# A change to a kernel

A Trainium2 kernel in raw Bass. Each change is traced through the code before it is run; then its result is given, and at the end why.

## The inputs

From the reference program:

~~~python
kernel_name = 'mk_conv_seq_d2_conv_nhwc256_r4_d6868b'
~~~

The reference program's inputs, by name, type and shape:

~~~text
x: float32 [1, 64, 64, 64]
L0_conv_sin_i: float32 [1, 64, 16]
L0_conv_cos_i: float32 [1, 64, 16]
L0_conv_sin_j: float32 [1, 64, 16]
L0_conv_cos_j: float32 [1, 64, 16]
L0_conv_gia: float32 [64]
L0_conv_bia: float32 [64]
L0_conv_gib: float32 [64]
L0_conv_bib: float32 [64]
L0_conv_Wq_i: float32 [64, 64]
L0_conv_Wkv_i: float32 [64, 128]
L0_conv_Wo_i: float32 [64, 64]
L0_conv_bo_i: float32 [64]
L0_conv_gja: float32 [64]
L0_conv_bja: float32 [64]
L0_conv_gjb: float32 [64]
L0_conv_bjb: float32 [64]
L0_conv_Wq_j: float32 [64, 64]
L0_conv_Wkv_j: float32 [64, 128]
L0_conv_Wo_j: float32 [64, 64]
L0_conv_bo_j: float32 [64]
L1_conv_ln1_w: float32 [64]
L1_conv_ln1_b: float32 [64]
L1_conv_in_proj_w: float32 [328, 64]
L1_conv_conv_w: float32 [192, 4]
L1_conv_conv_b: float32 [192]
L1_conv_dt_bias: float32 [8]
L1_conv_A_log: float32 [8]
L1_conv_D_param: float32 [8]
L1_conv_ssm_norm_w: float32 [128]
L1_conv_out_proj_w: float32 [64, 128]
L1_conv_ff_g: float32 [64]
L1_conv_ff_v: float32 [64, 64]
L1_conv_ff_b: float32 [64]
L1_conv_ln2_w: float32 [64]
L1_conv_ln2_b: float32 [64]
L1_conv_fc1_g: float32 [64]
L1_conv_fc1_v: float32 [64, 64]
L1_conv_fc1_b: float32 [64]
L1_conv_fc2_g: float32 [64]
L1_conv_fc2_v: float32 [64, 64]
L1_conv_fc2_b: float32 [64]
~~~

## The kernel

This version passes the check below. Parts that the changes do not touch are left out, as marked.

~~~python
from contextlib import ExitStack
import numpy as np
import concourse.bass as bass
from concourse import mybir
F32 = mybir.dt.float32
ALU = mybir.AluOpType
ACT = mybir.ActivationFunctionType
AX = mybir.AxisListType.X
P = 128
GRID = 64
DIM = 64
HEADS, HD = 4, 16
SSM_H, SSM_P, STATE = 8, 16, 32
INNER = SSM_H * SSM_P
LN_EPS = 1e-5
TILES = GRID // 2
CT = 8
CHUNKS = TILES // CT
CW = CT * GRID
ATT_CHUNKS = 2 * CHUNKS
UNITS = 2 * ATT_CHUNKS
ATT_STEPS = 25
CONSTS = dict(ident=P, half_ident=P, swap_sign=1, head_mask=2, v_mask=2 * HD, tri=GRID, tri_quarter=GRID,
              later=P, ident2=GRID, mean_bd=P, sp_mask=2)
PARAMS = dict(wqkv_j=5 * DIM, cos_j=GRID, sin_j=GRID, wqkv_i=3 * DIM, wo_j=P, wo_i=P, v_wide_j=P, v_wide_i=P,
# ... lines 26 to 28 left out
COLS = dict(ga_j=1, ba_j=1, gb_j=1, bb_j=1, ga_i=1, ba_i=1, gb_i=1, bb_i=1, bo_j=1, bo_i=1, ln1_w=1,
            ln1_b=1, ln2_w=1, ln2_b=1, ff_g=1, ff_b=1, fc1_g=1, fc1_b=1, fc2_g=1, fc2_b=1, conv_bbc=1)
def offsets(widths):
    at, out = 0, {}
    for name, w in widths.items():
        out[name] = (at, at + w)
        at += w
    return out, at
FOLD_STEP = 9
WEIGHTS = (dict(q=0, qs=1, k=2, ks=3, v=4), dict(q=0, k=1, v=2))
BIASES = (0, 5)
XT_STEP = (14, 16, 18, 19)
UT_STEP = (16, 18, 20, 21)
XP_STEP = (18, 18, 19, 19, 20, 20, 21, 21)
def attention_uses():
    steps = {-1: ([("xr", 0), ("k", 0), ("q", 0), ("v", 0)], [], [])}
    for n in range(ATT_STEPS):
        g, odd = divmod(n, 2)
        if n == 0:
            a, b, c = [("xr", 1), ("k", 1), ("q", 1)], [], []
        elif n == 1:
            a, b, c = [], [], [("xr", 2), ("k", 2)]
        elif n == 2:
            a, b, c = [], [("q", 2)], [("v", 1), ("xr", 3)]
        elif n == 3:
            a, b, c = [], [("k", 3)], [("bo", 0)]
        elif odd:
            a, b, c = [("wo", g - 2)] if g - 2 < ATT_CHUNKS - 1 else [], [("k", g + 2)], []
        else:
            a, b, c = [("wo", g - 2)] if g - 2 == ATT_CHUNKS - 1 else [], [("q", g + 1)], [("v", g)]
        a, b, c = ([(kind, k) for kind, k in uses if 0 <= k < ATT_CHUNKS] for uses in (a, b, c))
        if n == FOLD_STEP:
            c.append(("fold", 0))
        c += [("ut", q) for q in range(CHUNKS) if UT_STEP[q] == n]
        c += [("xt", q) for q in range(CHUNKS) if XT_STEP[q] == n]
        c += [("xp", k) for k, at in enumerate(XP_STEP) if at == n]
        steps[n] = (a, b, c)
    return steps
GROUPS = ((0, 8), (8, 16), (16, 24), (24, 28), (28, 32))
SQUARE_STEP = (20, 22, 27, 31, 33)
PROJ_STEP = (22, 24, 29, 32, 34)
NORM_STEP = (25, 27, 32, 35, 37)
MLP_STEPS = ((28, 29, 30), (28, 30, 31), (36, 37, 38), (37, 38, 39), (38, 39, 40))
TAIL_STEP = 33
SSM_STEPS = 41
LAPS = 3
SOFTPLUS_STEP = 8
DT_STEP = 22
DT_PARTS = ((0, 2 * len(XP_STEP)), (2 * len(XP_STEP), TILES))
def ssm_uses():
    before = [("bc", 0), ("z0", 0), ("z1", 0)]
    steps = {m: [] for m in range(SSM_STEPS)}
    for m in range(TILES // 2 - len(XP_STEP)):
        steps[m].append(("xp", len(XP_STEP) + m))
    for c in range(1, CHUNKS):
        steps[CT * (c - 1) + 2].append(("bc", c))
        steps[CT * (c - 1) + 4].append(("z0", c))
        steps[CT * (c - 1) + 5].append(("z1", c))
    for o in range(len(GROUPS)):
        steps[PROJ_STEP[o]] += [("ms", o), ("op", o)]
        steps[PROJ_STEP[o] + 1].append(("yo", o))
    for o in range(len(GROUPS)):
        for kind, at in zip(("f1", "f2", "fo"), MLP_STEPS[o]):
            steps[at].append((kind, o))
        steps[NORM_STEP[o]].append(("ht", o))
    return before, steps
def ring_plan(order, tail_at, scan_at):
    side, before, held, turn = [], [], [None, None, None], 0
    for r, use in enumerate(order[:tail_at + 2]):
        kind = use[0]
        if use in (("q", 0), ("k", 1)):
            banks = ()
        elif kind in ("k", "q", "v"):
            banks = (0, 1)
        elif kind in ("xr", "wo", "fold", "bo"):
            banks = (2,)
        else:
            banks = (turn % (3 if r < scan_at else 2),)
            turn = banks[0] + 1
        side.append(banks[0] if banks else 0)
        before.append([u for u in dict.fromkeys(held[b] for b in banks) if u])
        for b in banks:
            held[b] = use
    return side, before, held[2]
def build(nc, x, consts, params, cols, out):
    co, n_consts = offsets(CONSTS)
    po, n_params = offsets(PARAMS)
    lo, n_cols = offsets(COLS)
    att_slots = attention_uses()
    att_steps = {n: [use for slot in att_slots[n] for use in slot] for n in att_slots}
    ssm_before, ssm_steps = ssm_uses()
    order = [u for n in sorted(att_steps) for u in att_steps[n]] + ssm_before \
        + [u for m in range(SSM_STEPS) for u in ssm_steps[m]]
    ring_at = {use: r for r, use in enumerate(order)}
    tail_at = ring_at[next(u for m in range(TAIL_STEP, SSM_STEPS) for u in ssm_steps[m])]
    ring_side, ring_before, third_held = ring_plan(order, tail_at, ring_at[ssm_before[0]])
    x_v = x.rearrange("o (u t i) j c -> t i j (o u) c", t=2, i=2)
    x_rows = x.rearrange("o i (h j) c -> h (o i) (j c)", h=2)
    out_v = out.rearrange("o (u t i) j c -> t i j (o u) c", t=2, i=2)
    with ExitStack() as ctx:
        def sb(name, shape, where=ctx):
            return where.enter_context(nc.sbuf_tensor(name, shape, F32))
        def sem(name):
            return ctx.enter_context(nc.semaphore(name))
        ring = ctx.enter_context(nc.psum_tensor("ring", [P, 3 * CW], F32))
        score = ctx.enter_context(nc.psum_tensor("score", [P, 2 * CW], F32))
        p_turn = ctx.enter_context(nc.psum_tensor("p_turn", [P, 2 * CW], F32))
        oz = ctx.enter_context(nc.psum_tensor("oz", [P, CW], F32))
        RING = [ring[:, CW * b:CW * b + CW] for b in range(3)]
        SCORE, PT = ([t[:, CW * b:CW * b + CW] for b in range(2)] for t in (score, p_turn))
        OUT, OUT_Z = oz[:, 0:CW // 2], oz[:, CW // 2:CW]
        DEC, YT = (SCORE[0], SCORE[1], oz[:, :]), PT
        GB = (RING[2][:, 0:4 * GRID], RING[2][:, 4 * GRID:8 * GRID])
        def bank_of(r):
            tail = (RING[ring_side[tail_at]], RING[ring_side[tail_at + 1]]) + DEC
            return RING[ring_side[r]] if r < tail_at else tail[(r - tail_at) % len(tail)]
        c_sb = sb("c_sb", [P, n_consts])
        p_sb = sb("p_sb", [P, n_params])
        l_sb = sb("l_sb", [P, n_cols])
        def cst(name):
            return c_sb[:, co[name][0]:co[name][1]]
        def par(name):
            return p_sb[:, po[name][0]:po[name][1]]
        def col(name, a=0, b=P):
            return l_sb[a:b, lo[name][0]:lo[name][1]]
# ... lines 154 to 189 left out
        v_bd = sb("v_bd", [P, 2, CT * HEADS, 2 * HD], att)
# ... lines 191 to 256 left out
        xn_ready = sem("xn_ready")
# ... lines 258 to 267 left out
        rotated = sem("rotated")
# ... lines 269 to 332 left out
        def filled(eng, use):
            r = ring_at[use]
            eng.wait_ge(ring_filled, r + 1)
            return bank_of(r)
        def drained(eng, use):
            kind, g = use
            signal, count = {
                "xr": (xn_ready, g + 1), "v": (v_ready, 2 * g + 2), "k": (rotated, 4 * g + 2), "q": (rotated, 4 * g + 4),
                "bo": (bo_ready, 2), "wo": (wo_biased, g + 1),
                "xt": (x1_ready, g + 1), "ut": (u2_ready, g + 1), "bc": (bc_biased, g + 1),
                "z0": (z_ready, 2 * g + 1), "z1": (z_ready, 2 * g + 2), "xp": (dtv_ready, g + 1),
                "ms": (rms_logged, g + 1), "op": (y_normed, g + 1), "yo": (z1_ready, g + 1),
                "ht": (h_ready, g + 1), "f1": (f1_ready, g + 1), "f2": (f2_ready, g + 1),
                "fo": (o_added, g + 1), "fold": (w_out_ready, 1)}[kind]
            eng.wait_ge(signal, count)
        def ln_tiles(m):
            if m >= 2 * CHUNKS:
                return GROUPS[m - 2 * CHUNKS]
            return CT * (m % CHUNKS), CT * (m % CHUNKS) + CT
        def x_rows_of(a):
            return back[:, 4 * a:4 * a + 4, :].rearrange("p u n -> p (u n)")
        def x_tiles(first, end):
            return x_tok[:, first // 2:end // 2, :].rearrange("p u n -> p (u n)")
        def in_chunk(o):
            return slice(GRID * (GROUPS[o][0] % CT), GRID * (GROUPS[o][0] % CT + GROUPS[o][1] - GROUPS[o][0]))
        def side(o):
            return min(o, 1) if o != 2 else 0
        def tiled(ap):
            return ap.rearrange("p (t j) -> p t j", j=GRID)
        def x_of(layer, q):
            return x_tok[:, 4 * q:4 * q + 4, :].rearrange("p u n -> p (u n)")
        def groups(ap):
            return ap.rearrange("p (a c) -> p a c", c=DIM)
        def xn_cols(d, c, r, a):
            rows = slice(64 * r, 64 * r + 64)
            if d == 0:
                return xn_j[rows, 4 * c + 2 * a:4 * c + 2 * a + 2, :, :].rearrange("p k m i -> p (k m i)")
            return xn_i[rows, 16 * c:16 * c + 16, :].rearrange("p (w a m) k -> p a w (m k)", a=2, m=2)[:, a]
        def pair_of(use):
            return {("q", 0): score, ("k", 1): p_turn}.get(use, ring)
        def middle(use):
            return pair_of(use)[:, CW // 2:3 * CW // 2]
        def half_of(use, r):
            return pair_of(use)[:, CW // 2 * (r + 1):CW // 2 * (r + 2)]
        def outer_half(use, r):
            return pair_of(use)[:, 3 * CW // 2 * r:3 * CW // 2 * r + CW // 2]
        def outer(use):
            return pair_of(use)[:, 0:2 * CW].rearrange("p (x n) -> p x n", x=4)[:, 0:4:3, :]
        def weight(ap, d, name):
            return ap[:, DIM * WEIGHTS[d][name]:DIM * WEIGHTS[d][name] + DIM]
        def bias_at(d, name):
            at = BIASES[d] + WEIGHTS[d][name]
            return b_att[:, at:at + 1]
        def in_order(d, ap):
            if d == 0:
                return ap
            return ap.rearrange("p (s r j) -> p r s j", r=2, j=GRID // 2)
        def as_made(d, ap):
            if d == 0:
                return ap
            return ap.rearrange("p (r s j) -> p r s j", r=2, j=GRID // 2)
        def table_of(d, ap):
            return wide(ap) if d == 0 else ap.rearrange("p (t j) -> p t j", j=GRID)
        def wide(ap, n=CT):
            return ap.unsqueeze(1).broadcast_to([ap.shape[0], n, ap.shape[1]])
        def deep(ap, n):
            return ap.unsqueeze(2).broadcast_to([ap.shape[0], ap.shape[1], n])
        HALVES = [(tau, ip) for tau in range(2) for ip in range(2)]
        def part_of(tile, q, tau, ip):
            return tile[64 * tau:64 * tau + 64, 4 * q:4 * q + 4, DIM * ip:DIM * ip + DIM]
        def store(eng, o, tau):
            first, end = GROUPS[o]
            for ip in range(2):
                eng.dma_start(out_v[tau, ip, :, first // 2:end // 2],
                              x_tok[64 * tau:64 * tau + 64, first // 2:end // 2, DIM * ip:DIM * ip + DIM]).then_inc(out_done, 16)
# ... lines 408 to 417 left out
            def swap(g, slot):
                sp.wait_ge(rotated, 4 * g + 2 * slot + 2)
                sp.wait_ge((k_added, q_ready)[slot], g)
                for odd in range(2):
                    sp.dma_start(rot_swap[odd:P:2, slot, :], rot_sin[1 - odd:P:2, slot, :]).then_inc((k_swapped, q_swapped)[slot], 16)
            def tokens(q):
                for tau, ip in HALVES:
                    sp.dma_start(part_of(x_tok, q, tau, ip), x_v[tau, ip, :, 4 * q:4 * q + 4]).then_inc(x_in, 16)
# ... lines 426 to 451 left out
        def _(pe):
            def mm(dst, lhsT, rhs, start=True, stop=True):
                return pe.matmul(dst, lhsT, rhs, start=start, stop=stop, skip_group_check=True)
            def turn(dst, src, n=4):
                for k in range(n):
                    last = pe.transpose(dst[:, P * k:P * k + P], src[:, P * k:P * k + P], cst("ident"))
                return last
            def blank(n, cols):
                for _ in range(n):
                    mm(PT[1][:, 0:cols], y_t[:, 1, 3, 0:P], y_t[:, 1, 3, 0:cols])
# ... lines 462 to 481 left out
            def take(use):
                r = ring_at[use]
                tail = 2 + len(DEC)
                if r >= tail_at + tail:
                    drained(pe, order[r - tail])
                elif r >= tail_at + 2:
                    pe.wait_ge(dec_exped, TILES)
                else:
                    for held in ring_before[r]:
                        drained(pe, held)
                return bank_of(r)
            def att_use(use):
# ... lines 494 to 499 left out
                if kind in ("q", "k", "v"):
                    pe.wait_ge(w_scaled, 2 * d + 2)
                    if d == 0:
                        pe.wait_ge(xn_ready, c + 1)
                    else:
                        pe.wait_ge(xi_ready, CHUNKS)
                if kind in ("q", "k"):
                    for r in range(2):
                        for a in range(2):
                            last = mm(half_of(use, r)[64 * a:64 * a + 64, :], weight(w_att[d][64 * r:64 * r + 64, :], d, kind),
                                      xn_cols(d, c, r, a))
                    if g == 0:
                        for r in range(2):
                            for a in range(2):
                                last = mm(outer_half(use, r)[64 * a:64 * a + 64, :],
                                          weight(w_att[d][64 * r:64 * r + 64, :], d, kind + "s"), xn_cols(d, c, r, a))
                elif kind == "v" and d == 0:
                    for k in range(2):
                        for a in range(2):
                            for u in range(2):
                                last = mm(half_of(use, u)[:, DIM * (2 * k + a):DIM * (2 * k + a) + DIM],
                                          xn_cols(0, c, u, a)[:, P * k:P * k + P], weight(w_att[d][64 * u:64 * u + 64, :], d, "v"))
                elif kind == "v":
                    for u in range(2):
                        for k in range(2):
                            for a in range(2):
                                for m in range(2):
                                    for r in range(2):
                                        row = 64 * m + 32 * r
                                        last = mm(half_of(use, u)[row:row + 32, DIM * (2 * k + a):DIM * (2 * k + a) + DIM],
                                                  xn_i[64 * r:64 * r + 64, 16 * c + 8 * u + 4 * k + 2 * a + m, :],
                                                  weight(w_att[d][64 * r:64 * r + 64, :], d, "v"))
                elif kind == "xr":
                    pe.wait_ge(ln_done, g + 1)
                    last = turn(dst, xhat[:, g % 2, :])
                elif kind == "bo":
                    pe.wait_ge(mid_in, 16)
                    pe.wait_ge(bias_here, 2)
                    for d in range(2):
                        at = BIASES[d] + WEIGHTS[d]["v"]
                        last = mm(dst[:, d:d + 1], par("wo_" + "ji"[d]), b_att[:, at:at + 1])
                elif kind == "wo":
                    pe.wait_ge(o_ready, 2 * g + 2)
                    pe.wait_ge(mid_in, 16)
                    if d == 0:
                        made = o_t[:, g % 2, :].rearrange("p (r k a i) -> p a k r i", r=2, k=2, a=2)
                        for a in range(2):
                            last = mm(dst[:, CW // 2 * a:CW // 2 * a + CW // 2].rearrange("p (k r i) -> p k r i", k=2, r=2),
                                      par("wo_j"), made[:, a])
                    else:
                        last = mm(dst[:, :], par("wo_i"), o_t[:, g % 2, :])
                elif kind == "fold":
                    pe.wait_ge(out_scaled, 1)
                    for hh in range(2):
                        last = mm(dst[:, DIM * hh:DIM * hh + DIM], w_ops[:, P * hh:P * hh + P], par("ff_vt"))
                last.then_inc(ring_filled, 1)
            def ssm_use(use):
                kind, c = use
                dst = take(use)
                if kind == "xt":
                    half = cst("half_ident")
                    pe.wait_ge(y_ready, CHUNKS)
                    for n in range(CT):
                        for tau in range(2):
                            for m in range(2):
                                rows, row = slice(64 * m, 64 * m + 64), 64 * tau + 32 * m
                                mm(dst[row:row + 32, DIM * n:DIM * n + DIM], y_j[rows, 4 * (4 * c + n // 2) + 2 * tau + n % 2, :],
                                   half[rows, rows], start=n == 0, stop=False)
                    pe.wait_ge(y_ready, CHUNKS + c + 1)
                    for k in range(4):
# ... lines 570 to 639 left out
            for n in range(ATT_STEPS):
                if n < UNITS:
                    g, u = divmod(n, 2)
                    if u == 0:
# ... lines 644 to 647 left out
                    for k in range(2):
                        for m in range(2):
                            at = CW // 2 * u + P * k + GRID * m
                            for a in range(2):
                                for hp in range(2):
                                    rows = slice(64 * a + 32 * hp, 64 * a + 32 * hp + 32)
                                    dst = SCORE[hp][64 * a:64 * a + 64, 256 * k:256 * k + 256]
                                    last = mm(dst.rearrange("p (r m j) -> p m r j", r=2, m=2)[:, m], q_rot[rows, g % 2, at:at + GRID],
                                              k_bd[rows, g % 2, :, at:at + GRID])
                    last.then_inc(scored, 1)
                for use in att_slots[n][0]:
                    att_use(use)
                if 1 <= n <= UNITS:
                    e = n - 1
                    pe.wait_ge(exped, e + 1)
                    if e == 0:
                        drained(pe, ("k", 1))
                    for hp in range(2):
                        if e >= 1:
                            pe.wait_ge(p_copied, 2 * e + hp - 1)
                        turn(PT[hp], prob[:, e % 2, 4 * hp:4 * hp + 4, :].rearrange("p k n -> p (k n)")).then_inc(p_turned, 1)
                for use in att_slots[n][1]:
                    att_use(use)
                if 1 <= n <= UNITS:
                    e = n - 1
                    g, u = divmod(e, 2)
                    pe.wait_ge(p_copied, 2 * e + 2)
                    if u == 0:
                        pe.wait_ge(v_ready, 2 * g + 2)
                    if e >= 1:
                        pe.wait_ge(o_ready, e)
                    else:
                        pe.wait_ge(bias_here, 2)
                    pts = prob_t[:, e % 2, :, :].rearrange("p (hp k r) n -> p hp r k n", hp=2, k=2)
                    for k in range(2):
                        for a in range(2):
                            for h in range(HEADS):
                                mm(OUT[32 * h:32 * h + 32, P * k + GRID * a:P * k + GRID * a + GRID],
                                   v_bd[:, g % 2, 16 * u + 8 * k + 4 * a + h, :], pts[:, h // 2, h % 2, k, GRID * a:GRID * a + GRID])
                    for h in range(HEADS):
                        last = mm(OUT_Z[32 * h:32 * h + 32, :], cst("v_mask"), pts[:, h // 2, h % 2, :, :])
                    last.then_inc(av_done, 1)
                for use in att_slots[n][2]:
# ... lines 691 to 693 left out
            for m in range(SSM_STEPS):
                if m < TILES:
                    pe.wait_ge(a_masked, m + 1)
                    if m >= LAPS:
                        pe.wait_ge(dec_exped, m - LAPS + 1)
                    mm(DEC[m % LAPS][:, :], cst("later"), a_msk[:, m % LAPS, :, :].rearrange("p h t -> p (h t)"))\
                        .then_inc(decayed, 1)
                e = m - 2
# ... lines 702 to 738 left out
        def wait_ln_turned(eng, m):
            if m < CHUNKS:
                filled(eng, ("xr", m))
            elif m < 2 * CHUNKS:
                filled(eng, ("ut", m - CHUNKS))
            else:
                filled(eng, ("ht", m - 2 * CHUNKS))
        def ln_shape(m):
            n = ln_tiles(m)[1] - ln_tiles(m)[0]
            return n, GRID * n
        def ln_vector_a(v, m):
            ln_mean(v, m)
            ln_centre(v, m)
        def ln_source(m):
            return x_tiles(*ln_tiles(m)) if m >= CHUNKS else x_rows_of(m)
        def ln_mean(v, m):
            src = ln_source(m)
            n, w = ln_shape(m)
            v.tensor_reduce(ln_s[:, m, 0:n], groups(src), AX, ALU.add).then_inc(ln_sum, 1)
            v.wait_ge(ln_sum, m + 1)
            v.tensor_scalar(ln_n[:, m, 0:n], ln_s[:, m, 0:n], -1.0 / DIM, None, ALU.mult).then_inc(ln_negmean, 1)
        def ln_centre(v, m):
            src = ln_source(m)
            n, w = ln_shape(m)
            v.wait_ge(ln_negmean, m + 1)
            v.tensor_tensor(groups(cen[:, m % 2, 0:w]), groups(src), deep(ln_n[:, m, 0:n], DIM), ALU.add).then_inc(ln_centred, 1)
        def ln_scalar_a(a, m):
            n, w = ln_shape(m)
            a.wait_ge(ln_centred, m + 1)
            if m >= 2:
                a.wait_ge(ln_var, m - 1)
            a.activation(sqr[:, m % 2, 0:w], cen[:, m % 2, 0:w], ACT.Square).then_inc(ln_squared, 1)
        def ln_vector_b(v, m):
            n, w = ln_shape(m)
            v.wait_ge(ln_squared, m + 1)
            v.tensor_reduce(ln_v[:, m, 0:n], groups(sqr[:, m % 2, 0:w]), AX, ALU.add).then_inc(ln_var, 1)
        def ln_scalar_b(a, m):
            n, w = ln_shape(m)
            a.wait_ge(ln_var, m + 1)
            a.activation(ln_l[:, m, 0:n], ln_v[:, m, 0:n], ACT.Ln, bias=eps_col[:, 0:1], scale=1.0 / DIM).then_inc(ln_log, 1)
            a.wait_ge(ln_log, m + 1)
            a.activation(ln_r[:, m, 0:n], ln_l[:, m, 0:n], ACT.Exp, scale=-0.5).then_inc(ln_rstd, 1)
        def ln_vector_c(v, m):
            n, w = ln_shape(m)
            v.wait_ge(ln_rstd, m + 1)
            if m >= 2:
                wait_ln_turned(v, m - 2)
            v.tensor_tensor(groups(xhat[:, m % 2, 0:w]), groups(cen[:, m % 2, 0:w]), deep(ln_r[:, m, 0:n], DIM), ALU.mult)\
                .then_inc(ln_done, 1)
        def k_sum(engine, g):
            d = g // CHUNKS
            if g >= 1:
                engine.wait_ge(k_swapped, 32 * g)
            engine.wait_ge(rotated, 4 * g + 2)
            engine.tensor_tensor(in_order(d, k_rot[:, :]), as_made(d, rot_cos[:, 0, :]), as_made(d, rot_swap[:, 0, :]),
                                 ALU.add if g else ALU.subtract)\
                .then_inc(k_added, 1)
        def q_sum(engine, g):
            d = g // CHUNKS
            if g >= 1:
                engine.wait_ge(q_swapped, 32 * g)
            engine.wait_ge(rotated, 4 * g + 4)
            engine.tensor_tensor(in_order(d, q_rot[:, g % 2, :]), as_made(d, rot_cos[:, 1, :]), as_made(d, rot_swap[:, 1, :]),
                                 ALU.add if g else ALU.subtract)\
                .then_inc(q_ready, 1)
        def k_mask(engine, g, r):
            engine.tensor_scalar(k_bd[:, g % 2, r, :], k_rot[:, :], cst("head_mask")[:, r:r + 1], None, ALU.mult).then_inc(k_ready, 1)
        @block.vector
        def _(v):
# ... lines 808 to 823 left out
            def late_weights():
# ... lines 825 to 830 left out
                v.tensor_reduce(nrm_s[:, :], nrm_q[:, :, :], AX, ALU.add).then_inc(nrm_sum, 1)
                v.tensor_scalar(d_half[:, :], par("d_par"), 0.5, None, ALU.mult).then_inc(d_ready, 1)
                v.tensor_tensor(w_xdt[:, 0:INNER], par("w_xbc")[:, 0:INNER], par("tap_a")[:, 0:INNER], ALU.mult).then_inc(taps_ready, 1)
                v.tensor_copy(w_xdt[:, INNER:INNER + SSM_H], par("w_dt")).then_inc(taps_ready, 1)
# ... lines 835 to 837 left out
            def late_scales():
                v.wait_ge(nrm_rs, 1)
                for k, n in enumerate(("ff", "fc1", "fc2")):
                    v.tensor_tensor(nrm_g[:, k:k + 1], nrm_r[:, k:k + 1], col(f"{n}_g"), ALU.mult).then_inc(nrm_ready, 1)
                v.wait_ge(a_exped, 1)
                v.tensor_scalar(a_neg[:, :], a_exp[:, :], -1.0, None, ALU.mult).then_inc(a_ready, 1)
                v.wait_ge(d_ready, 1)
                v.tensor_tensor(d_ident[:, :, :], wide(cst("ident2"), SSM_H), deep(d_half[:, :], GRID), ALU.mult)\
                    .then_inc(d_ident_ready, 1)
            def dt_slices(part):
                cols_of = slice(SSM_H * DT_PARTS[part][0], SSM_H * DT_PARTS[part][1])
                return [dt_tmp[:, k, cols_of] for k in range(5)], [dt_fin[:, k, cols_of] for k in range(2)]
            def softplus_a(part):
                T, F = dt_slices(part)
                v.wait_ge(dtv_ready, DT_PARTS[part][1] // 2)
                v.scalar_tensor_tensor(T[1], T[0], -1.0, T[0], ALU.mult, ALU.max).then_inc(dt_chain, 1)
            def softplus_b(part):
                T, F = dt_slices(part)
                v.wait_ge(dt_act, 3 * part + 1)
                v.tensor_scalar(F[1], F[0], 1.0, None, ALU.add).then_inc(dt_chain, 1)
                v.wait_ge(dt_chain, 6 * part + 2)
                v.scalar_tensor_tensor(T[3], F[1], -1.0, F[0], ALU.add, ALU.subtract).then_inc(dt_chain, 1)
            def softplus_c(part):
                T, F = dt_slices(part)
# ... lines 862 to 870 left out
                v.tensor_tensor(F[0].rearrange("p (t h) -> p t h", h=SSM_H), T[1].rearrange("p (t h) -> p t h", h=SSM_H),
                                wide(a_neg[:, :], DT_PARTS[part][1] - DT_PARTS[part][0]), ALU.mult).then_inc(dt_ready, 1)
                v.tensor_scalar(F[1], T[1], 0.5, None, ALU.mult).then_inc(dt_ready, 1)
            def xp_use(n):
                src = filled(v, ("xp", n))[:, 0:2 * (INNER + SSM_H)].rearrange("p (t w) -> p t w", t=2)
                v.tensor_tensor(xv[:, 2 * n:2 * n + 2, :], src[:, :, 0:INNER], wide(par("conv_bx"), 2), ALU.add).then_inc(xv_ready, 1)
                v.tensor_tensor(dt_tmp[:, 0, 2 * SSM_H * n:2 * SSM_H * (n + 1)].rearrange("p (t h) -> p t h", t=2),
                                src[:, :, INNER:INNER + SSM_H], wide(par("dt_bias"), 2), ALU.add).then_inc(dtv_ready, 1)
            def att_use(use):
                kind, g = use
                if kind in ("k", "q"):
                    slot = ("k", "q").index(kind)
                    filled(v, use)
                    d = g // CHUNKS
                    if g >= 1:
                        v.wait_ge((k_added, q_ready)[slot], g)
                    if g >= 2:
                        v.wait_ge((k_swapped, q_swapped)[slot], 32 * (g - 1))
                    if d == 1:
                        v.wait_ge(sin_signed, 2)
                        v.wait_ge(late_in, 16)
                    bias = bias_at(d, kind)
                    v.scalar_tensor_tensor(rot_cos[:, slot, :].rearrange("p (t j) -> p t j", j=GRID),
                                           middle(use).rearrange("p (t j) -> p t j", j=GRID), bias, table_of(d, par("cos_" + "ji"[d])),
                                           ALU.add, ALU.mult).then_inc(rotated, 1)
                    if g >= 1:
                        v.scalar_tensor_tensor(rot_sin[:, slot, :].rearrange("p (t j) -> p t j", j=GRID),
                                               middle(use).rearrange("p (t j) -> p t j", j=GRID), bias, table_of(d, sin_s[d][:, 0:(GRID, CW)[d]]),
                                               ALU.add, ALU.mult).then_inc(rotated, 1)
                    else:
                        v.scalar_tensor_tensor(rot_swap[:, slot, :].rearrange("p (r n) -> p r n", r=2), outer(use),
                                               bias_at(d, kind + "s"),
                                               wide(sin_s[0][:, :], 2),
                                               ALU.add, ALU.mult).then_inc(rotated, 1)
                elif kind == "bo":
                    src = filled(v, use)
                    for d in range(2):
                        v.tensor_tensor(bo_v[:, d:d + 1], src[:, d:d + 1], col("bo_" + "ji"[d]), ALU.add).then_inc(bo_ready, 1)
                elif kind == "xt":
                    src = filled(v, use)
                    v.wait_ge(x_in, 64 * (g + 1))
                    v.scalar_tensor_tensor(x_of(0, g), src[:, :], -1.0, x_of(0, g), ALU.add, ALU.add).then_inc(x1_ready, 1)
                    v.wait_ge(x1_ready, g + 1)
                    ln_vector_a(v, CHUNKS + g)
                elif kind == "xp":
                    xp_use(g)
                elif kind == "fold":
                    src = filled(v, use)
                    for hh in range(2):
                        for s in range(2):
                            last = v.tensor_scalar(w_ofd[:, hh, s, :], src[:, DIM * hh:DIM * hh + DIM],
                                                   cst("sp_mask")[:, s:s + 1], None, ALU.mult)
                    last.then_inc(w_out_ready, 1)
            for use in att_steps[-1]:
                att_use(use)
                if use == ("k", 0):
                    k_sum(v, 0)
                if use == ("q", 0):
                    q_sum(v, 0)
            ln_vector_b(v, 1)
            ln_vector_c(v, 1)
            v.wait_ge(bias_made, 2)
            v.tensor_copy(b_att[:, 4:8], oz[:, 4:8]).then_inc(bias_here, 1)
            for n in range(ATT_STEPS):
                if n < UNITS:
                    v.wait_ge(scored, n + 1)
                    sc = score[:, :].rearrange("p (h j) -> p h j", j=GRID)
                    v.tensor_reduce(s_max[:, n % 2, :], sc, AX, ALU.max).then_inc(s_maxed, 1)
                e = n - 2
                if 0 <= e < UNITS:
                    g, u = divmod(e, 2)
                    v.wait_ge(z_inverted, e + 1)
                    if u == 0 and g >= 2:
                        filled(v, ("wo", g - 2))
                    v.tensor_tensor(o_t[:, g % 2, CW // 2 * u:CW // 2 * (u + 1)], OUT, z_inv[:, e % 2, :], ALU.mult).then_inc(o_ready, 1)
                if n < UNITS:
                    v.wait_ge(s_maxed, n + 1)
                    if n >= 2:
                        v.wait_ge(exped, n - 1)
                    v.tensor_tensor(s_cen[:, n % 2, :, :], sc, deep(s_max[:, n % 2, :], GRID), ALU.subtract)\
                        .then_inc(s_centred, 1)
                if n == 1:
                    ln_vector_c(v, 2)
                    v.wait_ge(xa_in[3], 32)
# ... lines 955 to 966 left out
                c = g - 2
                if (0 <= c < ATT_CHUNKS - 1) if odd else c == ATT_CHUNKS - 1:
                    v.wait_ge(wo_biased, c + 1)
                    made, e, b = y_t[:, 1, c % CHUNKS, :], wo_e[:, :], wo_b[:, :]
# ... lines 971 to 997 left out
            def z_use(use):
                hh, c = int(use[0][1]), use[1]
                src = filled(v, use)
                v.wait_ge(z_tanh, 2 * c + hh + 1)
                if c >= 2:
                    v.wait_ge(gated, 2 * (c - 2) + 2)
                v.scalar_tensor_tensor(z_s[:, c % 2, hh, :, :].rearrange("p t j -> p (t j)"), z_th[:, hh, :], 1.0, src[:, :],
                                       ALU.add, ALU.mult).then_inc(z_ready, 1)
            def bc_silu(c):
                v.wait_ge(bc_tanh, c + 1)
                if c >= 2:
                    v.wait_ge(g_scored, 2 * (c - 2) + 2)
                for dst, rows, ready in ((b_s, slice(0, 64), b_ready), (c_s, slice(64, 128), c_ready)):
                    v.scalar_tensor_tensor(dst[:, c % 2, :], b_c[rows, 1, :], 1.0, b_c[rows, 0, :], ALU.add, ALU.mult)\
                        .then_inc(ready, 1)
            def x_silu(k):
                v.wait_ge(xth_ready, k + 1)
                at = xv[:, 4 * k:4 * k + 4, :].rearrange("p t n -> p (t n)")
                v.scalar_tensor_tensor(at, xth[k % 2].rearrange("p t n -> p (t n)"), 1.0, at, ALU.add, ALU.mult)\
                    .then_inc(xs_ready, 1)
# ... lines 1018 to 1088 left out
        def _(a):
# ... lines 1090 to 1098 left out
            def late_weights():
                a.wait_ge(late_in, 16)
                a.activation(a_exp[:, :], par("a_log"), ACT.Exp).then_inc(a_exped, 1)
                a.wait_ge(nrm_sum, 1)
                a.activation(nrm_l[:, :], nrm_s[:, :], ACT.Ln).then_inc(nrm_log, 1)
                a.wait_ge(nrm_log, 1)
                a.activation(nrm_r[:, :], nrm_l[:, :], ACT.Exp, scale=-0.5).then_inc(nrm_rs, 1)
            def att_use(use):
                kind, g = use
                if kind == "v":
                    filled(a, use)
                    if g >= 2:
                        a.wait_ge(av_done, 2 * (g - 2) + 2)
                    else:
                        a.wait_ge(v_zeroed, 1)
                    for m in range(2):
                        rows = slice(64 * m, 64 * m + 64)
                        a.activation(v_bd[rows, g % 2, :, HD * m:HD * m + HD], middle(use)[rows, :].rearrange("p (t d) -> p t d", d=HD),
                                     ACT.Identity).then_inc(v_ready, 1)
                elif kind == "xr":
                    src = filled(a, use)
                    a.activation(xn_j[:, 4 * g:4 * g + 4, :, :].rearrange("p k h i -> p (k h i)"), src[:, :], ACT.Identity)\
                        .then_inc(xn_ready, 1)
                elif kind == "wo":
                    src = filled(a, use)
                    if g >= 1:
                        a.wait_ge(y_ready, g)
                    bias = bo_v[:, g // CHUNKS:g // CHUNKS + 1]
                    e, b = wo_e[:, :], wo_b[:, :]
                    a.wait_ge(bo_ready, 2)
                    if g >= CHUNKS:
                        src = src.rearrange("p (k r j) -> p k r j", k=CT, r=2)
                        e, b = (ap.rearrange("p (k j r) -> p k r j", k=CT, r=2) for ap in (e, b))
                    a.activation(e, src, ACT.Exp, bias=bias).then_inc(wo_exped, 1)
                    a.wait_ge(wo_exped, g + 1)
                    a.activation(b, src, ACT.Relu, bias=bias).then_inc(wo_biased, 1)
                elif kind == "ut":
                    src = filled(a, use)
                    a.activation(u2[:, g, :], src[:, :], ACT.Identity, bias=col("ln1_b"), scale=col("ln1_w")).then_inc(u2_ready, 1)
                    a.wait_ge(u2_ready, g + 1)
                    for m in range(2):
                        a.activation(ut_a[0:64, CT * g:CT * g + CT, m, :],
                                     u2[64 * m:64 * m + 64, g, :].rearrange("p (t j) -> p t j", j=GRID), ACT.Identity)\
                            .then_inc(ut_here, 1)
            def softplus_a(part):
                cols_of = slice(SSM_H * DT_PARTS[part][0], SSM_H * DT_PARTS[part][1])
                a.preload_act_table_set("natural_log_exp_and_others")
                a.wait_ge(dt_chain, 6 * part + 1)
                a.activation(dt_fin[:, 0, cols_of], dt_tmp[:, 1, cols_of], ACT.Exp, scale=-1.0).then_inc(dt_act, 1)
            def softplus_b(part):
                cols_of = slice(SSM_H * DT_PARTS[part][0], SSM_H * DT_PARTS[part][1])
                a.wait_ge(dt_chain, 6 * part + 2)
                a.activation(dt_tmp[:, 2, cols_of], dt_fin[:, 1, cols_of], ACT.Ln).then_inc(dt_act, 1)
                a.wait_ge(dt_act, 3 * part + 2)
                a.activation(dt_tmp[:, 4, cols_of], dt_tmp[:, 2, cols_of], ACT.Exp, scale=-1.0).then_inc(dt_act, 1)
            def k_masks(g):
                a.wait_ge(k_added, g + 1)
                for r in range(2):
                    a.activation(k_bd[:, g, r, :], k_rot[:, :], ACT.Identity, scale=cst("head_mask")[:, r:r + 1]).then_inc(k_ready, 1)
# ... lines 1158 to 1164 left out
            for n in range(ATT_STEPS):
                e = n - 1
                if 0 <= e < UNITS:
                    if e >= 2:
                        a.wait_ge(av_done, e - 1)
                    for hp in range(2):
                        a.wait_ge(p_turned, 2 * e + hp + 1)
                        a.activation(prob_t[:, e % 2, 4 * hp:4 * hp + 4, :].rearrange("p k n -> p (k n)"), PT[hp], ACT.Identity)\
                            .then_inc(p_copied, 1)
                for use in att_slots[n][0] + att_slots[n][1]:
                    att_use(use)
                if n == 1:
                    k_masks(1)
                if n < UNITS:
                    a.wait_ge(s_centred, n + 1)
                    if n >= 2:
                        a.wait_ge(p_turned, 2 * n - 2)
                    a.activation(prob[:, n % 2, :, :].rearrange("p k n -> p (k n)"),
                                 s_cen[:, n % 2, :, :].rearrange("p h j -> p (h j)"), ACT.Exp).then_inc(exped, 1)
                if 0 <= e < UNITS:
                    a.wait_ge(av_done, e + 1)
                    a.activation(z_log[:, e % 2, :], OUT_Z, ACT.Ln).then_inc(z_logged, 1)
                    a.wait_ge(z_logged, e + 1)
                    if e >= 2:
                        a.wait_ge(o_ready, e - 1)
                    a.activation(z_inv[:, e % 2, :], z_log[:, e % 2, :], ACT.Exp, scale=-1.0).then_inc(z_inverted, 1)
                if n == 2:
                    ln_scalar_b(a, 3)
                for use in att_slots[n][2]:
                    att_use(use)
                if n == 0:
                    ln_scalar_a(a, 2)
                    ln_scalar_b(a, 2)
                if n == 1:
                    ln_scalar_a(a, 3)
# ... lines 1200 to 1210 left out
            def bc_use(c):
                src = filled(a, ("bc", c))
                if c >= 1:
                    a.wait_ge(c_ready, c)
                a.activation(b_c[:, 0, :], src[:, :], ACT.Identity, bias=col("conv_bbc")).then_inc(bc_biased, 1)
                a.wait_ge(bc_biased, c + 1)
                a.activation(b_c[:, 1, :], b_c[:, 0, :], ACT.Tanh, scale=0.5).then_inc(bc_tanh, 1)
            def z_use(use):
                hh, c = int(use[0][1]), use[1]
                src = filled(a, use)
                if c >= 1:
                    a.wait_ge(z_ready, 2 * (c - 1) + hh + 1)
                a.activation(z_th[:, hh, :], src[:, :], ACT.Tanh, scale=0.5).then_inc(z_tanh, 1)
            def x_tanh(k):
                a.wait_ge(xv_ready, 2 * k + 2)
                if k >= 2:
                    a.wait_ge(xs_ready, k - 1)
                a.activation(xth[k % 2], xv[:, 4 * k:4 * k + 4, :], ACT.Tanh, scale=0.5).then_inc(xth_ready, 1)
            def spread_x(k):
                a.wait_ge(xs_ready, k + 1)
                if k >= 2:
                    a.wait_ge(y_summed, 4 * (k - 2) + 4)
                for s in range(2):
                    rows = slice(64 * s, 64 * s + 64)
                    a.activation(x_bd[rows, k % 2, :, :, s, :].rearrange("p t h n -> p (t h) n"),
                                 xv[rows, 4 * k:4 * k + 4, :].rearrange("p t (h n) -> p (t h) n", h=SSM_H), ACT.Identity)\
                        .then_inc(x_bd_ready, 1)
# ... lines 1238 to 1244 left out
            for m in range(SSM_STEPS):
# ... lines 1246 to 1250 left out
                for use in ssm_steps[m]:
# ... lines 1252 to 1272 left out
                    elif kind == "f1":
                        w = in_chunk(c)
                        src = filled(a, use)[:, 0:w.stop - w.start]
                        a.wait_ge(nrm_ready, 3)
                        a.activation(f_1[side(c)][:, w], src, ACT.Gelu, bias=col("fc1_b"), scale=nrm_g[:, 1:2]).then_inc(f1_ready, 1)
                        if c == 1:
                            a.preload_act_table_set("natural_log_exp_and_others")
# ... lines 1280 to 1305 left out
        def _(gp):
            gp.wait_ge(params_in, 16)
            gp.wait_ge(cols_in, 16)
            def scale_weights(d):
                n, mid, end = "ji"[d], DIM * WEIGHTS[d]["k"], DIM * len(WEIGHTS[d])
                gp.tensor_scalar(w_att[d][:, 0:mid], par(f"wqkv_{n}")[:, 0:mid], col(f"ga_{n}"), None, ALU.mult).then_inc(w_scaled, 1)
                gp.tensor_scalar(w_att[d][:, mid:end], par(f"wqkv_{n}")[:, mid:end], col(f"gb_{n}"), None, ALU.mult)\
                    .then_inc(w_scaled, 1)
# ... lines 1314 to 1317 left out
            def rotary(g):
                if g >= 2:
                    gp.wait_ge(k_ready, 2 * g)
                k_sum(gp, g)
                gp.wait_ge(k_added, g + 1)
                if g >= 2:
                    gp.wait_ge(scored, 2 * (g - 1))
                    for r in range(2):
                        k_mask(gp, g, r)
                q_sum(gp, g)
            def copy_xn(q):
                gp.wait_ge(xn_ready, q + 1)
                gp.tensor_copy(xn_i[:, :, :].rearrange("p i (h k) -> p k h i", h=2)[:, 4 * q:4 * q + 4], xn_j[:, 4 * q:4 * q + 4, :, :])\
                    .then_inc(xi_ready, 1)
            gp.memset(v_bd[:, :, :, :], 0.0).then_inc(v_zeroed, 1)
            gp.wait_ge(mid_in, 16)
            scale_weights(1)
# ... lines 1335 to 1337 left out
            for g in range(1, ATT_CHUNKS):
# ... lines 1339 to 1341 left out
                if g == 2:
                    gp.wait_ge(late_in, 16)
                    gp.tensor_scalar(sin_s[1][:, :], par("sin_i"), cst("swap_sign"), None, ALU.mult).then_inc(sin_signed, 1)
            gp.wait_ge(y_ready, ATT_CHUNKS)
            gp.memset(dtx[:, :, :, :, :, :], 0.0).then_inc(ssm_zeroed, 1)
            gp.memset(x_bd[:, :, :, :, :, :], 0.0).then_inc(ssm_zeroed, 1)
            gp.wait_ge(ssm_zeroed, 2)
            gp.wait_ge(dt_ready, 2)
            def scale_x(k, s):
                gp.wait_ge(xs_ready, k + 1)
                if k >= 2:
                    gp.wait_ge(y_summed, 4 * (k - 2) + 4)
                rows = slice(64 * s, 64 * s + 64)
                gp.tensor_tensor(dtx[rows, k % 2, :, :, s, :].rearrange("p t h n -> p (t h) n"),
                                 xv[rows, 4 * k:4 * k + 4, :].rearrange("p t (h n) -> p (t h) n", h=SSM_H),
                                 dt_fin[rows, 1, 4 * SSM_H * k:4 * SSM_H * (k + 1)].unsqueeze(2).broadcast_to([64, 4 * SSM_H, SSM_P]),
                                 ALU.mult).then_inc(dtx_ready, 1)
            before, count = ssm_zeroed, 2
            for m in range(SSM_STEPS):
                if m < TILES:
                    gp.wait_ge(before, count)
                    if m >= LAPS:
                        gp.wait_ge(decayed, m - LAPS + 1)
# ... lines 1365 to 1369 left out
                for k, sp in {1: ((0, 0), (0, 1))}.get(m, (((m + 1) // 4, (m + 1) % 4),) if m >= 3 and (m + 1) % 4 < 2 else ()):
                    if k < TILES // 4:
                        gp.wait_ge(before, count)
                        scale_x(k, sp)
                        before, count = dtx_ready, 2 * k + sp + 1
                if m - 2 in SQUARE_STEP[0:CHUNKS - 1]:
                    c = SQUARE_STEP.index(m - 2)
                    gp.wait_ge(before, count)
                    gp.wait_ge(y_squared, c + 1)
                    gp.tensor_tensor(y_sq[:, 0, :], y_sq[:, 0, :], y_sq[:, 1, :], ALU.add).then_inc(squares_added, 1)
                    before, count = squares_added, c + 1
def constants():
    co, width = offsets(CONSTS)
    c = np.zeros((P, width), np.float32)
    row = np.arange(P)
    half, pos = row // 64, row % 64
    def put(name, value):
        c[:, co[name][0]:co[name][1]] = value
# ... lines 1388 to 1401 left out
    return c
def stack(*rows):
    a = np.concatenate(rows, axis=0)
    return np.concatenate([a, np.zeros((P - a.shape[0], a.shape[1]), a.dtype)], axis=0)
def two(w):
    z = np.zeros_like(w)
    return np.concatenate([np.concatenate([w, z], 1), np.concatenate([z, w], 1)], 0)
def pack(inp):
# ... lines 1410 to 1415 left out
    def put(name, value):
        p[:, po[name][0]:po[name][1]] = value
    def put_col(name, value):
        c[:value.shape[0], lo[name][0]] = value
    pair = np.arange(HD) ^ 1
    for d in "ji":
# ... lines 1422 to 1427 left out
        wo = l0(f"Wo_{d}").reshape(HD, HEADS, DIM).transpose(1, 0, 2).reshape(DIM, DIM)
        put(f"wo_{d}", two(wo).reshape(2, HEADS, HD, P).transpose(1, 0, 2, 3).reshape(P, P))
        at = np.arange(GRID) if d == "j" else np.concatenate([np.tile(np.arange(r, GRID, 2), CT) for r in range(2)])
        put(f"cos_{d}", np.tile(l0(f"cos_{d}")[0].T[:, at], (2 * HEADS, 1)))
        put(f"sin_{d}", np.tile(l0(f"sin_{d}")[0].T[pair][:, at], (2 * HEADS, 1)))
        for k in ("ga", "ba", "gb", "bb"):
            put_col(f"{k}_{d}", np.tile(l0(k[0] + d + k[1]), 2))
        put_col(f"bo_{d}", np.tile(l0(f"bo_{d}"), 2))
# ... lines 1436 to 1452 left out
    for n in ("ff", "fc1", "fc2"):
        put(f"{n}_v", np.concatenate([l1(f"{n}_v")] * 2, 0))
        put_col(f"{n}_g", np.tile(l1(f"{n}_g"), 2))
        put_col(f"{n}_b", np.tile(l1(f"{n}_b"), 2))
# ... lines 1457 to 1460 left out
    for n in ("ln1_w", "ln1_b", "ln2_w", "ln2_b"):
        put_col(n, np.tile(l1(n), 2))
# ... lines 1463 to 1465 left out
def kernel(**inputs):
    import concourse.bacc as bacc
    from concourse.bass_utils import run_bass_kernel_spmd
    inp = {k: np.asarray(v) for k, v in inputs.items()}
    params, cols = pack(inp)
    arrays = {"x": np.ascontiguousarray(inp["x"]), "consts": constants(), "params": params, "cols": cols}
    nc = bacc.Bacc("TRN2", target_bir_lowering=False, num_devices=1)
    aps = {n: nc.dram_tensor(n, a.shape, mybir.dt.from_np(a.dtype), kind="ExternalInput").ap() for n, a in arrays.items()}
    out = nc.dram_tensor("out", (1, GRID, GRID, DIM), F32, kind="ExternalOutput").ap()
    build(nc, out=out, **aps)
    r = run_bass_kernel_spmd(nc, [arrays], core_ids=[0])
    return r.results[0]["out"]
~~~

## The check

Each version is built for the chip and then run in the instruction-level simulator with its race detector on. The run must end, and the outputs must be finite and agree with the reference within bounds. A version can fail by a data race, a semaphore race, a deadlock, NaN or inf, wrong values, a read of memory that it has not written, or a refusal by the build. The simulator fills memory that was never written with NaN and refuses most reads of bytes that still belong to an earlier tile.

## Change 1, to the kernel above

~~~diff
--- before.py
+++ after.py
@@ -93,23 +93,28 @@
         steps[NORM_STEP[o]].append(("ht", o))
     return before, steps
 def ring_plan(order, tail_at, scan_at):
-    side, before, held, turn = [], [], [None, None, None], 0
+    side, before, held, turn = [], [], {}, 2
     for r, use in enumerate(order[:tail_at + 2]):
         kind = use[0]
         if use in (("q", 0), ("k", 1)):
-            banks = ()
-        elif kind in ("k", "q", "v"):
-            banks = (0, 1)
+            cells = ()
+        elif use == ("k", 0):
+            cells = ("0 mid", "0 out", "1 mid", "1 out")
+        elif kind in ("k", "q"):
+            cells = ("0 mid", "1 mid")
+        elif kind == "v":
+            cells = ("0 out", "1 out")
         elif kind in ("xr", "wo", "fold", "bo"):
-            banks = (2,)
+            cells = ("2",)
         else:
-            banks = (turn % (3 if r < scan_at else 2),)
-            turn = banks[0] + 1
-        side.append(banks[0] if banks else 0)
-        before.append([u for u in dict.fromkeys(held[b] for b in banks) if u])
-        for b in banks:
-            held[b] = use
-    return side, before, held[2]
+            bank = turn % (3 if r < scan_at else 2)
+            cells = ("2",) if bank == 2 else (f"{bank} mid", f"{bank} out")
+            turn = bank + 1
+        side.append(int(cells[0][0]) if cells else 0)
+        before.append([u for u in dict.fromkeys(held.get(c) for c in cells) if u])
+        for c in cells:
+            held[c] = use
+    return side, before, held["2"]
 def build(nc, x, consts, params, cols, out):
     co, n_consts = offsets(CONSTS)
     po, n_params = offsets(PARAMS)
@@ -517,7 +522,7 @@
                     for k in range(2):
                         for a in range(2):
                             for u in range(2):
-                                last = mm(half_of(use, u)[:, DIM * (2 * k + a):DIM * (2 * k + a) + DIM],
+                                last = mm(outer_half(use, u)[:, DIM * (2 * k + a):DIM * (2 * k + a) + DIM],
                                           xn_cols(0, c, u, a)[:, P * k:P * k + P], weight(w_att[d][64 * u:64 * u + 64, :], d, "v"))
                 elif kind == "v":
                     for u in range(2):
@@ -526,7 +531,7 @@
                                 for m in range(2):
                                     for r in range(2):
                                         row = 64 * m + 32 * r
-                                        last = mm(half_of(use, u)[row:row + 32, DIM * (2 * k + a):DIM * (2 * k + a) + DIM],
+                                        last = mm(outer_half(use, u)[row:row + 32, DIM * (2 * k + a):DIM * (2 * k + a) + DIM],
                                                   xn_i[64 * r:64 * r + 64, 16 * c + 8 * u + 4 * k + 2 * a + m, :],
                                                   weight(w_att[d][64 * r:64 * r + 64, :], d, "v"))
                 elif kind == "xr":
@@ -668,8 +673,8 @@
                         turn(PT[hp], prob[:, e % 2, 4 * hp:4 * hp + 4, :].rearrange("p k n -> p (k n)")).then_inc(p_turned, 1)
                 for use in att_slots[n][1]:
                     att_use(use)
-                if 1 <= n <= UNITS:
-                    e = n - 1
+                if 2 <= n <= UNITS + 1:
+                    e = n - 2
                     g, u = divmod(e, 2)
                     pe.wait_ge(p_copied, 2 * e + 2)
                     if u == 0:
@@ -936,7 +941,7 @@
                     v.wait_ge(scored, n + 1)
                     sc = score[:, :].rearrange("p (h j) -> p h j", j=GRID)
                     v.tensor_reduce(s_max[:, n % 2, :], sc, AX, ALU.max).then_inc(s_maxed, 1)
-                e = n - 2
+                e = n - 3
                 if 0 <= e < UNITS:
                     g, u = divmod(e, 2)
                     v.wait_ge(z_inverted, e + 1)
@@ -1113,7 +1118,8 @@
                         a.wait_ge(v_zeroed, 1)
                     for m in range(2):
                         rows = slice(64 * m, 64 * m + 64)
-                        a.activation(v_bd[rows, g % 2, :, HD * m:HD * m + HD], middle(use)[rows, :].rearrange("p (t d) -> p t d", d=HD),
+                        a.activation(v_bd[rows, g % 2, :, HD * m:HD * m + HD].rearrange("p (x t) d -> p x t d", x=2),
+                                     outer(use)[rows].rearrange("p x (t d) -> p x t d", d=HD),
                                      ACT.Identity).then_inc(v_ready, 1)
                 elif kind == "xr":
                     src = filled(a, use)
@@ -1181,6 +1187,7 @@
                         a.wait_ge(p_turned, 2 * n - 2)
                     a.activation(prob[:, n % 2, :, :].rearrange("p k n -> p (k n)"),
                                  s_cen[:, n % 2, :, :].rearrange("p h j -> p (h j)"), ACT.Exp).then_inc(exped, 1)
+                e = n - 2
                 if 0 <= e < UNITS:
                     a.wait_ge(av_done, e + 1)
                     a.activation(z_log[:, e % 2, :], OUT_Z, ACT.Ln).then_inc(z_logged, 1)
~~~

### Trace

1. The hunks, in order.
 - `ring_plan`: `held` goes from three banks to cells ("0 mid", "0 out", "1 mid", "1 out", "2"), and `turn` starts at 2. k/q claim the mid cells, v the out cells, and `("k", 0)` all four.
 - PE v for d==0 and d==1: the destination moves from `half_of` to `outer_half`.
 - PE attention product: e = n-2, for n from 2 to 17.
 - Vector `o_t`: e = n-3.
 - Scalar v copy: reads `outer(use)` and writes `v_bd` as "p x t d".
 - Scalar z: e is rebound to n-2 after the exp.

2. Constants: TILES=32, CHUNKS=4, ATT_CHUNKS=8, UNITS=16, ATT_STEPS=25. The last product, e=15, falls at PE step 17, its z at Scalar step 17 and its `o_t` at Vector step 18. All lie inside 25 steps.

3. Does the v copy keep its shape and mapping? `outer` views 1024 columns as four blocks of 256 and takes blocks 0 and 3. `outer_half(use, 0)` is columns 0:256 and `outer_half(use, 1)` is 768:1024, so x equals u. Each block gives t=16, d=16, and the 32 rows of `v_bd` split as 2×16. The product reads `16 * u + 8 * k + 4 * a + h`, the old mapping. The access has partition plus three dimensions. Closed.

4. Could the later product deadlock, first trips? PE step 2 makes score 2, turns e=1, then does product 0, waiting `p_copied` 2 (Scalar step 1), `v_ready` 2 and `bias_here` 2. Scalar step 2 copies e=1 with no `av_done` wait, makes exp 2, then waits `av_done` 1. Vector step 3 waits `z_inverted` 1, from Scalar step 2. PE step 3 product 1 waits `o_ready` 1, which Vector step 3 gives after `scored` 4, and PE has already issued that score. No cycle.

5. Middle trip, n=8. PE product 6 waits `p_copied` 14 (Scalar step 7) and `o_ready` 6 (o_t 5, Vector step 8). Vector step 8 needs `z_inverted` 6, from Scalar step 7, and that needs `av_done` 6 from PE step 7. Scalar step 8 copies e=7 into `prob_t` slot 1 after `av_done` 6, so product 5 has left that slot. The order holds.

6. Last trips. wo 6 at PE step 17 needs `o_ready` 14, from Vector step 16. wo 7 at step 18 needs 16, from the start of Vector step 18, fed by product 15 at PE step 17 and z 15 at Scalar step 17. `o_t` reuse for chunk g waits for wo g-2, which PE made at step 2g+1, before Vector step 2g+3. It ends.

7. `z_inv` slot reuse: Scalar at step e+2 waits `o_ready` e-1, given by Vector step e+1. `v_bd` reuse: v g at step 2g waits `av_done` 2g-2, which product 2g-3 gives at PE step 2g-1. Product 2g at step 2g+2 waits `v_ready` 2g+2. Both are covered.

8. Rotating banks with `turn` = 2: xt 0 (step 14) takes bank 2 behind wo 4, and wo 5 (step 15) then waits `x1_ready` 1 from Vector step 14. ut 0 takes bank 0 behind q 7 and v 7, and xt 1 takes bank 1. ut 1 (step 18) takes bank 2 behind wo 7, drained at Scalar step 18. `held["2"]` exists. No cycle shows among the printed lines.

9. Byte overlap among k, q and v. k 0 writes mid and outer; v 0 finds k 0 in both out cells and waits `rotated` 2, whose second increment is the outer read. q 1 waits on k 0 through the mid cells. Afterwards mid is columns 256:768 and out is 0:256 plus 768:1024, which are disjoint. No two accesses share bytes unordered.

10. Does disjoint suffice? The Trainium skill's "PSUM — Partial Sum Buffer" states that two engines on one bank and 32-partition quadrant at once raise a collision even at disjoint columns, and that guards go by bank and quadrant. Bank 0 is columns 0:512, so it holds "0 mid" and "0 out"; bank 1 holds the other pair.

11. Is v 0 against q 1 ordered? q 1 waits `xn_ready` 2, from Scalar's xr 1, queued behind the v 0 copies. ScalarE is stated as a strict FIFO queue, which leans towards order here, though the Trainium skill warns that a queue is no substitute for a completion wait on Vector reads after writes. This pair is weak evidence.

12. Is v 1 against q 2 ordered? Order of uses: k0 q0 v0, k1, q1, k2, q2 (step 2, slot b), v1 (step 2, slot c). PE fills q 2 in banks 0 and 1, then does product 0, then `take(("v", 1))`. The old `held` gave q 2, hence `rotated` 12. Now both out cells give v 0, hence `v_ready` 2. The other waits are `w_scaled` 2 and `xn_ready` 2. Product 0 waits only `p_copied` 2, `v_ready` 2 and `bias_here` 2. None follows Vector's q 2 reads of `middle(use)`, which begin only after `ring_filled` for q 2.

13. Does a later chain close it? Not through `o_ready`: at e=0 that wait is absent. At step 4, q 3 is filled in slot b and product 2 waits `o_ready` 2, which comes from Vector step 4. The q 3 read is itself a slot b use, and its place in that step is in lines left out. So for v 1 nothing printed orders PE's writes to all partitions of banks 0 and 1 after Vector's two `scalar_tensor_tensor` reads of those banks.

14. The opposite side is also open: k 3 at step 3 claims only mid cells and waits q 2 drained, not v 1. Scalar may be reading v 1 from the outer halves while PE writes k 3 to the same banks. Vector's k 3 read can also meet Scalar's v 1 read.

15. Row tiles: for d==0, q and v write bank r from row group r. For d==1, v puts each row group in its own quadrant. Every k, q and v product is a single start/stop, so cleared bits lose no sum.

16. Left out: att_use, biases, constants, late_weights, pack, softplus_c and ssm_use are partly hidden, and no verdict rests on them.

17. Weighing. Arithmetic, shapes and the delayed pipeline hold up. The one fault is v 1 written by PE in the banks from which Vector reads q 2, with no wait between, repeated by k 3 against v 1. A detector working on bytes alone would let it through, which leaves real doubt. By bank, the expected failure is a data race of the bank-conflict kind, first at v 1.

Verdict before the run: it fails with a data race (chance of passing: 43 in 100).

### Result

The version failed with a data race.

~~~text
PsumBankConflict: PSUM bank conflict (core 0): PE WRITE(ring) and the earlier DVE READ(ring) both use PSUM bank 0, partitions 0-31, and nothing orders them: the earlier instruction is DVE instruction #44 and engine PE is only synchronized with DVE instructions through #40.
Prior Instruction I-2756 : DVE TensorScalarPtr out=[dt.float32@rot_sin_set+512:[[1024, 128], [1, 512]]] in=[dt.float32@ring_set+256:[[1536, 128], [1, 512]], dt.float32@b_att_set:[[8, 128], [1, 1]], dt.float32@sin_s0_set:[[256, 128], [0, 8], [1, 64]]] op0=AluOpType.add reverse0=False op1=AluOpType.mult reverse1=False apply_transpose=False is_tensor_scalar_addr=False is_scalar_tensor_tensor=True is_tensor_tensor_scan=False negate_second_output=False  update:S[rotated]++1
Current Instruction I-389 :  PE Matmult wait:S[xn_ready]>=2 out=[dt.float32@ring_set:[[1536, 128], [1, 64]]] in=[dt.float32@w_att0_set+256:[[320, 64], [1, 64]], dt.float32@xn_j_set+512:[[2048, 64], [1, 128]]] start_tensor_calc=True stop_tensor_calc=True tile_size=(64, 128) tile_position=(0, 0) 
~~~

## Trying a fix

Steps 12 and 14 found this: I-389 is v 1, writing `ring` from column 0; I-2756 (#44) is the q 2 read at `ring`+256 into `rot_sin` slot 1. PE knows DVE only through #40. Waits must cover every cell of a bank, which also orders k 3 after v 1.

~~~diff
--- before.py
+++ after.py
@@ -112,5 +112,5 @@
             turn = bank + 1
         side.append(int(cells[0][0]) if cells else 0)
-        before.append([u for u in dict.fromkeys(held.get(c) for c in cells) if u])
+        before.append([u for u in dict.fromkeys(held[h] for h in held if any(h[0] == c[0] for c in cells)) if u])
         for c in cells:
             held[c] = use
~~~

PE now drains q 2 (`rotated` 12) before v 1 and v 1 (`v_ready` 4) before k 3; later trips follow the same rule. The outer halves, rotation and delayed product stay. The waits among k, q and v match the order the passing kernel used, so a new deadlock looks unlikely: the `o_t` of Vector step n needs product n-3. The remaining risk is a fault of the later product or of the new rotation in left-out lines, which the early stop could have hidden. Chance of passing: 84 in 100.

The patched version passed the check.

The patched version passed, though not on a chip: PE again waits at bank level and the fault is cured. It gives up overlap of v with k and q across the cell split; the outer halves, rotation and later product stay, none tested alone. Naming step 14 for k 3 was too strong: `xn_ready` 4, from Scalar's xr 3 behind the v 1 copies, already ordered that pair, taking `c` as chunk 3 where its line is left out.

## Why change 1 failed

The rule that decides the case is the Trainium skill's, in "PSUM — Partial Sum Buffer": accesses by different engines are kept apart by bank and quadrant, not by address. Before the change, `banks = (0, 1)` for k, q and v made v 1 inherit q 2. A chip could be affected too, where the accesses overlap in time: the page measured `PSUM_COLLISION` and wrong reads for a TensorE write beside a VectorE read, disjoint columns included.

The trace in hindsight. The forecast was right, and steps 10 and 12 decided it.

Step 14 is false for its named pair: "Scalar may be reading v 1 from the outer halves while PE writes k 3". k 3 also waits `xn_ready` c+1 = 4 (the line setting `c` is left out; chunk 3 taken). xr 3 gives that value, and Scalar runs it after the v 1 copies on a strict FIFO queue. "Vector's k 3 read can also meet Scalar's v 1 read" falls by the same wait, and so does step 17's "repeated by k 3 against v 1".

The concern does hold for a later pair as far as the printed lines go. k 4 waits `xi_ready` 4, which stems from xr 3 and so says nothing of the v 2 copies that follow it. So step 17's "The one fault is v 1" is too narrow. In the patched version k 4 waits for v 2 through `ring_before`.

The result settles step 17's doubt about a byte-only detector: the check works by bank.

To carry over. When a PSUM reuse plan is split into column ranges smaller than a 2 KiB bank, check that any two accesses by different engines to one bank and quadrant are still ordered, whatever their columns, two reads included. Before calling a pair open, list the later instruction's other waits as well, since one may already follow the earlier access.
